# A change to a kernel

A Trainium2 kernel in raw Bass. Each change is traced through the code before it is run; then its result is given, and at the end why.

## The inputs

From the reference program:

~~~python
kernel_name = 'mk_adaln_attn_ffn_d1_seqx_r8_6bf23b'
~~~

The reference program's inputs, by name, type and shape:

~~~text
x: float32 [2, 512, 128]
cond_8: float32 [2, 8]
L0_cond_W_up: float32 [8, 256, 128]
L0_cond_b_up: float32 [8, 256]
L0_cond_W_gate: float32 [8, 256, 128]
L0_cond_b_gate: float32 [8, 256]
L0_cond_W_down: float32 [8, 128, 256]
L0_cond_b_down: float32 [8, 128]
L0_attn_Wq: float32 [128, 128]
L0_attn_bq: float32 [128]
L0_attn_Wk: float32 [128, 128]
L0_attn_bk: float32 [128]
L0_attn_Wv: float32 [128, 128]
L0_attn_bv: float32 [128]
L0_attn_Wo: float32 [128, 128]
L0_attn_bo: float32 [128]
L0_attn_conv_w: float32 [16, 16, 3]
L0_attn_conv_b: float32 [16]
L0_cond2_W_base: float32 [128, 128]
L0_cond2_b_base: float32 [128]
L0_cond2_As: float32 [8, 16, 128]
L0_cond2_Bs: float32 [8, 128, 16]
L0_ffn_wg: float32 [128, 8]
L0_ffn_w1: float32 [8, 128, 512]
L0_ffn_b1: float32 [8, 512]
L0_ffn_w2: float32 [8, 512, 128]
L0_ffn_b2: float32 [8, 128]
~~~

## The kernel

This version passes the check below. Parts that the changes do not touch are left out, as marked.

~~~python
import numpy as np
import concourse.bass as bass
from concourse import mybir
from contextlib import ExitStack
B, S, C = 2, 512, 128
H, DH, TAPS = 16, 8, 3
E, HE, HID = 8, 256, 512
T = B * S
NT = T // 128
QT = S // 128
G = 4
NG = H // G
U = G * QT
RING = 8
AHEAD = 4
TURN = 3
STAGES = 14
CAP = T // E
VW = 32
NJ = HID // 128
BQ, BK, BO, BB, CW = 0, 1, 2, 3, 4
CB = CW + H * TAPS
B1 = CB + H
WG = B1 + E * NJ
LW = WG + E
BV = LW + B
NCOLS = BV + C
WU, WGT, WD, EB = 0, HE, 2 * HE, 2 * HE + 2 * C
EW = EB + 5
ID, TRI, IO8, IP, IOTA = 0, 128, 256, 264, 272
NCONST = IOTA + E * CAP
def build(nc, cond, wexp, xT, wqkvo, lora, cols, b2row, w1, w2, consts, out):
    f32, f32r = mybir.dt.float32, mybir.dt.float32r
    u32 = mybir.dt.uint32
    ALU, ACT, AX = mybir.AluOpType, mybir.ActivationFunctionType, mybir.AxisListType
    with ExitStack() as ctx:
        def sb(name, shape, dt=f32):
            return ctx.enter_context(nc.sbuf_tensor(name, shape, dt))
        def sem(name):
            return ctx.enter_context(nc.semaphore(name))
        banks = [ctx.enter_context(nc.psum_tensor(n, [128, 512], f32))
                 for n in ("sc0", "sc1", "sc2", "sc3", "tp0", "tp1", "pvbank", "misc")]
        SC, TP, PV, MISC = banks[0:4], banks[4:6], banks[6], banks[7]
# ... lines 44 to 48 left out
        xTs = sb("xTs", [128, T])
# ... lines 50 to 52 left out
        weff = sb("weff", [128, B, 128])
        col = sb("col", [128, NCOLS])
# ... lines 55 to 57 left out
        cst = sb("cst", [128, NCONST])
        ones = sb("ones", [128, 128])
        ident, tri = cst[:, ID:ID + 128], cst[:, TRI:TRI + 128]
        RAW = sb("RAW", [128, NG, S])
        yT, q32 = RAW[:, 0:B, :], RAW[:, B, :]
        Qh = sb("Qh", [128, B, S], f32r)
        Ql = sb("Ql", [128, B, S], f32r)
        Kp = sb("Kp", [128, B, S + 2])
        V = sb("V", [128, B, QT, H, DH])
# ... lines 67 to 75 left out
        nbias = sb("nbias", [128, RING])
        Pb = sb("Pb", [128, RING, S])
        PT = sb("PT", [128, G, QT, S])
        rec = sb("rec", [128, NG, QT, G])
        O = sb("O", [128, QT, C])
        OT = sb("OT", [128, S])
        x1T = sb("x1T", [128, S])
        X1 = sb("X1", [128, NT, C])
        zT = sb("zT", [128, S])
        Zh = sb("Zh", [128, NT, C], f32r)
        Zl = sb("Zl", [128, NT, C], f32r)
        lg = sb("lg", [128, QT, E])
# ... lines 88 to 94 left out
        SR = sb("SR", [128, T])
        D = sb("D", [128, NT, T], f32r)
# ... lines 97 to 102 left out
        DT = flat[:, 0:1024]
        HT = [flat[:, 1024 + 512 * i:1536 + 512 * i].rearrange("p (j s) -> p j s", j=NJ) for i in range(2)]
        CT = flat[:, 2048:3072]
        OUT = flat[:, 3072:4096].rearrange("p (t m) -> p t m", t=NT)
# ... lines 107 to 115 left out
        def _(sp):
            sp.dma_start(condS[:, :], cond).then_inc(s["cond"], 16)
            sp.dma_start(xTs[:, :], xT).then_inc(s["xt"], 16)
            sp.wait_ge(s["cidx"], B)
            for b in range(B):
# ... lines 121 to 131 left out
        def _(pool):
            pool.memset(ones[:, :], 1.0).then_inc(s["ones"], 1)
            for b in range(B):
                pool.memset(Kp[:, b, 0:1], 0.0).then_inc(s["kpad"], 1)
                pool.memset(Kp[:, b, S + 1:S + 2], 0.0).then_inc(s["kpad"], 1)
            pool.memset(Vst[:, :, :, DH:DH + 1], 1.0).then_inc(s["vpad"], 1)
            pool.memset(Vst[:, :, :, DH + 1:VW], 0.0).then_inc(s["vpad"], 1)
            pool.wait_ge(s["cols"], 16)
            def fetch_taps(hd, o, n):
                src = col[:, CW + TAPS * o:CW + TAPS * (o + 1)] if isinstance(o, int) else \
                    col[:, bass.ds(CW + TAPS * o, TAPS)]
                pool.wait_ge(s["d"], hd)
                pool.tensor_copy(cwS[:, n, :], src).then_inc(s["cw"], 1)
            def low_half(hd, n):
                pool.wait_ge(s["cw"], hd + 3)
                pool.wait_ge(s["hi"], hd + 1)
                pool.tensor_tensor(Kl[:, n, :], kc[:, :], Kh[:, n, :].bitcast(f32), ALU.subtract)\
                    .then_inc(s["lo"], 1)
            def outer_taps(hd, b, n):
                pool.tensor_scalar(ta[:, :], Kp[:, b, 0:S], cwS[:, n, 0:1], 1.0, ALU.mult, ALU.mult)\
                    .then_inc(s["ac"], 1)
                pool.tensor_scalar(tc_[:, :], Kp[:, b, 2:S + 2], cwS[:, n, 2:3], 1.0, ALU.mult, ALU.mult)\
                    .then_inc(s["ac"], 1)
                pool.wait_ge(s["ac"], 2 * hd + 2)
                if not isinstance(hd, int) or hd >= 2:
                    pool.wait_ge(s["kc"], hd - 1)
                pool.tensor_tensor(td[:, n, :], ta[:, :], tc_[:, :], ALU.add).then_inc(s["d"], 1)
# ... lines 159 to 188 left out
        def _(act):
            act.dma_start(col[:, :], cols).then_inc(s["cols"], 16)
            act.dma_start(wq[:, :, :], wqkvo).then_inc(s["wq"], 16)
            act.dma_start(lo_w[:, :, :], lora).then_inc(s["lora"], 16)
            act.dma_start(cst[:, :], consts).then_inc(s["cst"], 16)
            def high_first(hd):
                act.wait_ge(s["kc"], hd + 1)
                act.activation(Kh[:, hd, :], kc[:, :], ACT.Copy).then_inc(s["hi"], 1)
# ... lines 197 to 199 left out
            for b in range(B):
# ... lines 201 to 212 left out
                act.wait_ge(s["qev"], b + 1)
                act.activation(Qh[:, b, :], q32[:, :], ACT.Copy).then_inc(s["qhi"], 1)
            high_first(1)
            def high_half(hd, n):
                act.wait_ge(s["kc"], hd + 1)
                act.wait_ge(s["sc"], QT * (hd - 1))
                act.activation(Kh[:, n, :], kc[:, :], ACT.Copy).then_inc(s["hi"], 1)
            def exp(n, k):
                act.wait_ge(s["mx"], n + 2)
                act.activation(Pb[:, k, :], Pb[:, k, :], ACT.Exp, bias=nbias[:, k:k + 1], scale=-1.0)\
                    .then_inc(s["ex"], 1)
            def stage_values(b, g):
                act.wait_ge(s["pv"], H * b + G * g + 1)
                src = V[:, b, :, bass.ds(G * g, G), :] if not isinstance(g, int) else \
                    V[:, b, :, G * g:G * g + G, :]
                act.activation(Vst[:, :, :, 0:DH], src, ACT.Copy).then_inc(s["vst"], 1)
            def after(b, k):
                tiles = slice(QT * b, QT * (b + 1))
                by_token = MISC[:, :].rearrange("p (t m) -> p t m", t=QT)
                if k == 4:
                    act.wait_ge(s["o2t"], b + 1)
                    act.activation(OT[:, :], MISC[:, :], ACT.Copy).then_inc(s["ote"], 1)
                elif k == 6:
                    act.wait_ge(s["xtr"], b + 1)
                    act.activation(X1[:, tiles, :], by_token, ACT.Copy).then_inc(s["xte"], 1)
                elif k == 8:
                    act.wait_ge(s["ztr"], b + 1)
                    act.activation(Zh[:, tiles, :], by_token, ACT.Copy).then_inc(s["zhi"], 1)
                elif k == 9:
                    act.wait_ge(s["nl"], b + 1)
                    act.activation(es[:, :, :], lg[:, :, :], ACT.Exp).then_inc(s["nla"], 1)
                elif k == 11:
                    act.wait_ge(s["srm"], b + 1)
                    act.activation(SR[:, S * b:S * (b + 1)], MISC[:, :], ACT.Copy).then_inc(s["sre"], 1)
            def unit(b, g, u):
                n = U * (NG * b + g) + u
                hd = H * b + G * g + u // QT
                if u % QT == 0 and (not isinstance(g, int) or hd + 2 < B * H):
                    high_half(hd + 2, (u // QT) % 2)
                if not isinstance(g, int) or n + AHEAD < U * NG * B:
                    exp(n + AHEAD, (u + AHEAD) % RING)
                if b == 1 and isinstance(g, int) and g == 0 and u >= 4:
                    after(0, u - 4)
                if u % 2 == 1:
                    act.wait_ge(s["tp"], n + 2)
                    act.activation(PT[:, u // QT % G, :, (u % QT) * 128:(u % QT + 1) * 128],
                                   TP[1][:, :].rearrange("p (k q) -> p k q", k=QT), ACT.Copy)\
                        .then_inc(s["eva"], 1)
                if u == 3:
                    stage_values(b, g)
            act.wait_ge(s["vev"], B)
            act.wait_ge(s["vpad"], 2)
            for k in range(AHEAD):
                exp(k, k)
            for u in range(TURN):
                unit(0, 0, u)
            with act.Fori(0, NG - 1) as g:
                for u in range(TURN, U + TURN):
                    unit(0, g, u)
            for u in range(TURN, U):
                unit(0, NG - 1, u)
            for u in range(U + TURN):
                unit(1, 0, u)
            with act.Fori(1, NG - 1) as g:
                for u in range(TURN, U + TURN):
                    unit(1, g, u)
            for u in range(TURN, U):
                unit(1, NG - 1, u)
            for k in range(STAGES):
# ... lines 282 to 284 left out
            for e in range(E):
                if e % 2 == 0:
# ... lines 287 to 289 left out
                    for j in range(NJ):
                        act.activation(HT[0][:, j, :], SC[2][:, j * 128:(j + 1) * 128], ACT.Relu,
                                       bias=col[:, B1 + NJ * e + j:B1 + NJ * e + j + 1]).then_inc(s["heva"], 1)
                act.wait_ge(s["eom"], e + 1)
                act.activation(EOh[:, e, :], TP[e % 2][:, 0:C], ACT.Copy).then_inc(s["eoh"], 1)
            act.wait_ge(s["cmb"], 1)
            act.activation(CT[:, 0:512], PV[:, :], ACT.Copy).then_inc(s["ctea"], 1)
        @block.vector
        def _(dve):
            dve.memset(nbias[:, 0:1], 0.0).then_inc(s["evd"], 1)
            dve.memset(nbias[:, 1:2], 0.0).then_inc(s["raw"], 1)
            dve.memset(nbias[:, 2:3], 0.0).then_inc(s["mx"], 1)
            dve.memset(spare[:, 0:2], 0.0).then_inc(s["spare"], 1)
            dve.wait_ge(s["cond"], 16)
            for b in range(B):
                dve.max(cmax[:, 8 * b:8 * b + 8], condS[:, E * b:E * b + E]).then_inc(s["cmax"], 1)
# ... lines 306 to 311 left out
            for b in range(B):
                dve.tensor_scalar(bs[:, b, :], lo_w[:, 1, :], col[:, LW + b:LW + b + 1], 2.0,
                                  ALU.mult, ALU.mult).then_inc(s["bsc"], 1)
            for b in range(B):
                dve.wait_ge(s[f"we{b}"], 16)
                dve.tensor_scalar(hb[:, b, :], we[:, b, EB:EB + 2], 0.5, None, ALU.mult).then_inc(s["hb"], 1)
            for b in range(B):
                dve.wait_ge(s["wefmm"], b + 1)
                dve.tensor_tensor(weff[:, b, :], MISC[:, 0:C], lo_w[:, 2, :], ALU.add).then_inc(s["wefe"], 1)
            def middle_tap(hd, b, o, n):
                at = CW + TAPS * o + 1
                w = col[:, at:at + 1] if isinstance(o, int) else col[:, bass.ds(at, 1)]
                dve.wait_ge(s["d"], hd + 1)
                dve.wait_ge(s["lo"], hd)
                dve.scalar_tensor_tensor(kc[:, :], Kp[:, b, 1:S + 1], w, td[:, n, :], ALU.mult, ALU.add)\
                    .then_inc(s["kc"], 1)
            for b in range(B):
# ... lines 329 to 334 left out
                for i in range(2):
                    dve.wait_ge(s["sm"], 2 * b + i + 1)
                    dve.wait_ge(s["mlp"], 4 * b + 3 + i)
                    dve.scalar_tensor_tensor(Hb[b][i], SC[2 + i][:, :], we[:, b, EB + 2 + i:EB + 3 + i],
                                             Sb_[b][i], ALU.add, ALU.mult).then_inc(s["hm"], 1)
                dve.wait_ge(s["ymm"], b + 1)
                dve.tensor_scalar(yT[:, b, :], TP[0][:, :], we[:, b, EB + 4:EB + 5], None, ALU.add)\
# ... lines 342 to 346 left out
                dve.tensor_scalar(q32[:, :], TP[1][:, :], col[:, BQ:BQ + 1], -float(DH) ** -0.5,
                                  ALU.add, ALU.mult).then_inc(s["qev"], 1)
                dve.wait_ge(s["vmm"], b + 1)
                bv = col[:, BV:BV + C].rearrange("p (h d) -> p h d", d=DH)
# ... lines 351 to 357 left out
            def maximum(n, k, o):
                cb = col[:, CB + o:CB + o + 1] if isinstance(o, int) else col[:, bass.ds(CB + o, 1)]
                dve.wait_ge(s["sc"], n + 1)
                dve.tensor_scalar(Pb[:, k, :], SC[k % 4][:, :], cb, None, ALU.subtract, ALU.min,
                                  accum_out=nbias[:, k:k + 1]).then_inc(s["mx"], 1)
            def raw_out(b, g):
                dve.wait_ge(s["pv"], H * b + G * g + G + 1)
                dst = RAW[:, g:g + 1, :] if isinstance(g, int) else RAW[:, bass.ds(g, 1), :]
                dve.tensor_copy(dst, PV[:, :].rearrange("p (a q) -> p a q", a=1)).then_inc(s["raw"], 1)
            def over_experts(a):
                return a.rearrange("p (t a) -> p t a", a=1).broadcast_to([128, QT, E])
            io8 = cst[:, IO8:IO8 + E].rearrange("p (a e) -> p a e", a=1).broadcast_to([128, QT, E])
            lmax, ssum, rs, gmax, idx, pos, keep, s1 = (r1[:, i, :] for i in range(8))
            def after(b, k):
                tiles = slice(QT * b, QT * (b + 1))
                n = [14 * b + (9 if k == 10 else 0)]
                def step(ins):
                    n[0] += 1
                    ins.then_inc(s["nr"], 1)
                    dve.wait_ge(s["nr"], n[0])
                if k < 4:
                    dve.wait_ge(s["otr"], NG * b + k + 1)
                    t = MISC[:, :].rearrange("p (j t w) -> p t j w", j=G, t=QT)
                    dve.reciprocal(rec[:, k, :, :], t[:, :, :, DH]).then_inc(s["rcp"], 1)
                    dve.wait_ge(s["rcp"], NG * b + k + 1)
                    r = rec[:, k, :, :].rearrange("p t (j a) -> p t j a", a=1)
                    dve.tensor_tensor(O[:, :, k * G * DH:(k + 1) * G * DH].rearrange("p t (j d) -> p t j d", d=DH),
                                      t[:, :, :, 0:DH], r.broadcast_to([128, QT, G, DH]), ALU.mult)\
                        .then_inc(s["on"], 1)
                elif k == 5:
                    dve.wait_ge(s["wo"], b + 1)
                    dve.scalar_tensor_tensor(x1T[:, :], MISC[:, :], col[:, BO:BO + 1], xTs[:, S * b:S * (b + 1)],
                                             ALU.add, ALU.add).then_inc(s["x1"], 1)
                elif k == 7:
                    dve.wait_ge(s["zmm"], b + 1)
                    dve.tensor_scalar(zT[:, :], MISC[:, :], col[:, BB:BB + 1], None, ALU.add).then_inc(s["zte"], 1)
                elif k == 8:
                    dve.wait_ge(s["zhi"], b + 1)
                    dve.tensor_tensor(Zl[:, tiles, :], MISC[:, :].rearrange("p (t m) -> p t m", t=QT),
                                      Zh[:, tiles, :].bitcast(f32), ALU.subtract).then_inc(s["zlo"], 1)
                elif k == 9:
                    L = MISC[:, 0:QT * E].rearrange("p (t e) -> p t e", e=E)
                    dve.wait_ge(s["lgm"], b + 1)
                    step(dve.tensor_reduce(lmax, L, AX.X, ALU.max))
                    dve.tensor_tensor(lg[:, :, :], L, over_experts(lmax), ALU.subtract).then_inc(s["nl"], 1)
                    dve.wait_ge(s["nla"], b + 1)
                    step(dve.tensor_reduce(ssum, es[:, :, :], AX.X, ALU.add))
# ... lines 405 to 409 left out
                    step(dve.tensor_reduce(idx, eq[:, :, :], AX.X, ALU.min))
                    step(dve.tensor_scalar(s1, idx, float(E), None, ALU.add))
                    dve.tensor_tensor(mask[:, tiles, :], io8, over_experts(s1), ALU.is_equal).then_inc(s["msk"], 1)
                elif k == 10:
                    dve.wait_ge(s["cum"], b + 1)
                    cum = MISC[:, 64:64 + QT * E].rearrange("p (t e) -> p t e", e=E)
                    step(dve.tensor_tensor(eq[:, :, :], cum, mask[:, tiles, :], ALU.mult))
                    step(dve.tensor_reduce(pos, eq[:, :, :], AX.X, ALU.add))
                    step(dve.tensor_scalar(keep, pos, float(CAP), None, ALU.is_le))
                    dve.tensor_tensor(gval[:, tiles], gmax, keep, ALU.mult).then_inc(s["rt"], 1)
                    step(dve.scalar_tensor_tensor(s1, idx, float(CAP), pos, ALU.mult, ALU.add))
                    step(dve.tensor_tensor(s1, s1, keep, ALU.mult))
                    dve.tensor_scalar(slot[:, tiles], s1, -1.0, None, ALU.add).then_inc(s["slt"], 1)
                    dve.wait_ge(s["slt"], b + 1)
                    for q in range(QT):
                        dve.tensor_scalar(diag[:, q, :], ident, slot[:, QT * b + q:QT * b + q + 1], None, ALU.mult)\
                            .then_inc(s["dg"], 1)
                elif k >= 11:
                    for t in {11: (0, 1), 12: (2,), 13: (3,)}.get(k, ()):
                        t += QT * b
                        dve.tensor_scalar(D[:, t, :], cst[:, IOTA:IOTA + T], slot[:, t:t + 1], None, ALU.is_equal)\
                            .then_inc(s["disp0"], 1)
            def unit(b, g, u):
                n = U * (NG * b + g) + u
                m, j = u + AHEAD, u // QT
                if not isinstance(g, int) or n + AHEAD < U * NG * B:
                    over = isinstance(g, int) and G * g + m // QT >= H
                    maximum(n + AHEAD, m % RING, G * g + m // QT - (H if over else 0))
                if b == 1 and isinstance(g, int) and g == 0 and u >= 4:
                    after(0, u - 4)
                if u % 2 == 0:
                    dve.wait_ge(s["tp"], n + 2)
                    dve.tensor_copy(PT[:, j % G, :, (u % QT) * 128:(u % QT + 1) * 128],
                                    TP[0][:, :].rearrange("p (k q) -> p k q", k=QT))\
                        .then_inc(s["evd"], 1)
                if u % QT == 2 and (not isinstance(g, int) or H * b + G * g + j + 3 < B * H):
                    over = isinstance(g, int) and G * g + j + 3 >= H
                    middle_tap(H * b + G * g + j + 3, b + 1 if over else b,
                               G * g + j + 3 - (H if over else 0), (j + 1) % 2)
                if u == U + 2:
                    if isinstance(g, int) and b:
                        dve.wait_ge(s["otr"], NG * b)
                    raw_out(b, g)
                elif u == 2 and b == 1:
                    raw_out(0, NG - 1)
            middle_tap(1, 0, 1, 1)
            for k in range(AHEAD):
                maximum(k, k, 0)
            middle_tap(2, 0, 2, 0)
            for u in range(TURN):
                unit(0, 0, u)
            with dve.Fori(0, NG - 1) as g:
                for u in range(TURN, U + TURN):
                    unit(0, g, u)
            for u in range(TURN, U):
                unit(0, NG - 1, u)
            dve.wait_ge(s["cst"], 16)
            for u in range(U + TURN):
                unit(1, 0, u)
            with dve.Fori(1, NG - 1) as g:
                for u in range(TURN, U + TURN):
                    unit(1, g, u)
            for u in range(TURN, U):
                unit(1, NG - 1, u)
            raw_out(1, NG - 1)
            for k in range(STAGES):
                after(1, k)
            dve.wait_ge(s["dsp"], 2)
            dve.tensor_copy(DT[:, 512:1024], SC[1][:, :]).then_inc(s["dted"], 1)
            dve.wait_ge(s["sre"], B)
            def spread(e):
                dve.tensor_scalar(D[:, e, :], SR[:, :], cst[:, IP + e:IP + e + 1], None, ALU.is_equal)\
                    .then_inc(s["dt2"], 1)
# ... lines 483 to 495 left out
            dve.wait_ge(s["cmb"], 2)
            dve.tensor_copy(CT[:, 512:1024], MISC[:, :]).then_inc(s["cted"], 1)
            for t in range(NT):
                dve.wait_ge(s["ftr"], t // QT + 1)
                bank = SC[t // QT]
                dve.scalar_tensor_tensor(OUT[:, t, :], bank[:, (t % QT) * 128:(t % QT + 1) * 128],
                                         gval[:, t:t + 1], X1[:, t, :], ALU.mult, ALU.add).then_inc(s["fo"], 1)
        @block.tensor
        def _(pe):
            pe.wait_ge(s["lora"], 16)
            for b in range(B):
                pe.wait_ge(s["bsc"], b + 1)
                if b:
                    pe.wait_ge(s["wefe"], b)
                pe.matmul(MISC[:, 0:C], lo_w[:, 0, :], bs[:, b, :], start=True, stop=True).then_inc(s["wefmm"], 1)
            pe.wait_ge(s["xt"], 16)
            pe.wait_ge(s["wq"], 16)
            for b in range(B):
# ... lines 514 to 525 left out
                for i in range(2):
                    pe.wait_ge(s["hm"], 2 * b + i + 1)
                    mm = pe.matmul(TP[0][:, :], we[:, b, WD + i * C:WD + (i + 1) * C], Hb[b][i],
                                   start=(i == 0), stop=(i == 1))
                mm.then_inc(s["ymm"], 1)
                pe.wait_ge(s["yev"], b + 1)
                if b:
                    pe.wait_ge(s["kev"], b)
                pe.matmul(PV[:, :], wq[:, 1, :], yT[:, b, :], start=True, stop=True).then_inc(s["kmm"], 1)
                if b:
                    pe.wait_ge(s["qev"], b)
                pe.matmul(TP[1][:, :], wq[:, 0, :], yT[:, b, :], start=True, stop=True).then_inc(s["qmm"], 1)
                if b == 0:
                    pe.wait_ge(s["wefe"], B)
                else:
                    pe.wait_ge(s["vev"], b)
                for k in range(QT):
                    mm = pe.matmul(MISC[:, k * 128:(k + 1) * 128], yT[:, b, k * 128:(k + 1) * 128], wq[:, 2, :],
                                   start=True, stop=True)
                mm.then_inc(s["vmm"], 1)
            def scores(n, hd, b, u):
                k, q = u % 4, u % QT
                qh, ql = Qh[:, b, q * 128:(q + 1) * 128], Ql[:, b, q * 128:(q + 1) * 128]
                h2 = (u // QT) % 2
                if q == 0:
                    pe.wait_ge(s["hi"], hd + 1)
                    pe.wait_ge(s["lo"], hd + 1)
                pe.wait_ge(s["mx"], n - 2)
                pe.matmul(SC[k][:, :], ql, Kh[:, h2, :], start=True, stop=False)
                pe.matmul(SC[k][:, :], qh, Kl[:, h2, :], start=False, stop=False)
                pe.matmul(SC[k][:, :], qh, Kh[:, h2, :], start=False, stop=True).then_inc(s["sc"], 1)
            def outputs(hd, j, gi):
                pe.wait_ge(s["evd"], 2 * hd + 3)
                pe.wait_ge(s["eva"], 2 * hd + 3)
                if j == 0:
                    pe.wait_ge(s["vst"], gi + 1)
                    pe.wait_ge(s["raw"], gi + 1)
                for k in range(QT):
                    for t in range(QT):
                        mm = pe.matmul(PV[32 * t:32 * t + VW, 128 * j:128 * (j + 1)], Vst[:, k, j, :],
                                       PT[:, j, k, 128 * t:128 * (t + 1)], start=(k == 0), stop=(k == QT - 1))
                mm.then_inc(s["pv"], 1)
            def after(b, k):
                def turn(src, name):
                    for q in range(QT):
                        mm = pe.transpose(MISC[:, q * 128:(q + 1) * 128], src(q), ident)
                    mm.then_inc(s[name], 1)
                if k < 4:
                    if k:
                        pe.wait_ge(s["on"], NG * b + k)
                    elif b:
                        pe.wait_ge(s["sre"], b)
                    pe.wait_ge(s["raw"], NG * (b + 1) + 1)
                    turn(lambda j: RAW[:, k, j * 128:(j + 1) * 128], "otr")
                elif k == 4:
                    pe.wait_ge(s["on"], NG * (b + 1))
                    turn(lambda q: O[:, q, :], "o2t")
                elif k == 5:
                    pe.wait_ge(s["ote"], b + 1)
                    pe.matmul(MISC[:, :], wq[:, 3, :], OT[:, :], start=True, stop=True).then_inc(s["wo"], 1)
                elif k == 6:
                    pe.wait_ge(s["x1"], b + 1)
                    turn(lambda q: x1T[:, q * 128:(q + 1) * 128], "xtr")
                elif k == 7:
                    pe.wait_ge(s["xte"], b + 1)
                    pe.matmul(MISC[:, :], weff[:, b, :], x1T[:, :], start=True, stop=True).then_inc(s["zmm"], 1)
                elif k == 8:
                    pe.wait_ge(s["zte"], b + 1)
                    turn(lambda q: zT[:, q * 128:(q + 1) * 128], "ztr")
                elif k == 9:
                    pe.wait_ge(s["zlo"], b + 1)
                    for q in range(QT):
                        mm = pe.matmul(MISC[:, q * E:(q + 1) * E], zT[:, q * 128:(q + 1) * 128],
                                       col[:, WG:WG + E], start=True, stop=True)
                    mm.then_inc(s["lgm"], 1)
                elif k == 10:
                    pe.wait_ge(s["msk"], b + 1)
                    for q in range(QT):
                        t = QT * b + q
                        for p in range(t + 1):
                            mm = pe.matmul(MISC[:, 64 + q * E:64 + (q + 1) * E], ones[:, :] if p < t else tri,
                                           mask[:, p, :], start=(p == 0), stop=(p == t))
                    mm.then_inc(s["cum"], 1)
                elif k == 11:
                    pe.wait_ge(s["dg"], QT * (b + 1))
                    pe.matmul(MISC[:, :], ones[:, :], diag, start=True, stop=True).then_inc(s["srm"], 1)
            def unit(b, g, u):
                gi = NG * b + g
                n, m = U * gi + u, u + AHEAD
                if not isinstance(g, int) or n + AHEAD < U * NG * B:
                    over = isinstance(g, int) and G * g + m // QT >= H
                    scores(n + AHEAD, H * b + G * g + m // QT, b + 1 if over else b, m)
                pe.wait_ge(s["ex"], n + 2)
                pe.wait_ge(s["evd" if u % 2 == 0 else "eva"], (U // 2) * gi + u // 2 + 1)
                for k in range(QT):
                    mm = pe.transpose(TP[u % 2][:, k * 128:(k + 1) * 128],
                                      Pb[:, u % RING, k * 128:(k + 1) * 128], ident)
                mm.then_inc(s["tp"], 1)
                if u % QT == 1 and not (isinstance(g, int) and b + g == 0 and u == 1):
                    outputs(H * b + G * g + u // QT - 1, (u // QT - 1) % G, gi - (1 if u == 1 else 0))
                if b == 1 and isinstance(g, int) and g == 0 and u >= 3:
                    after(0, u - 3)
            pe.wait_ge(s["cst"], 16)
            pe.wait_ge(s["ones"], 1)
            pe.wait_ge(s["hm"], 2 * B)
            pe.transpose(TP[0][:, 0:128], ones[:, :], ident).then_inc(s["tp"], 1)
            pe.transpose(TP[0][:, 128:256], ones[:, :], ident).then_inc(s["pv"], 1)
            for k in range(AHEAD):
                if k == 0:
                    pe.wait_ge(s["qhi"], B)
                    pe.wait_ge(s["qlo"], B)
# ... lines 637 to 641 left out
                pe.matmul(SC[k][:, :], qh, Kl[:, 0, :], start=False, stop=False)
                pe.matmul(SC[k][:, :], qh, Kh[:, 0, :], start=False, stop=True).then_inc(s["sc"], 1)
            for u in range(TURN):
                unit(0, 0, u)
            with pe.Fori(0, NG - 1) as g:
                for u in range(TURN, U + TURN):
                    unit(0, g, u)
            for u in range(TURN, U):
                unit(0, NG - 1, u)
            for u in range(U + TURN):
                unit(1, 0, u)
            with pe.Fori(1, NG - 1) as g:
                for u in range(TURN, U + TURN):
                    unit(1, g, u)
            for u in range(TURN, U):
                unit(1, NG - 1, u)
            outputs(B * H - 1, G - 1, B * NG - 1)
            for k in range(STAGES):
                after(1, k)
            for h in range(2):
                for t in range(NT):
# ... lines 663 to 666 left out
                    mm = pe.matmul(SC[h][:, :], Zh[:, t, :], D[:, t, 512 * h:512 * (h + 1)],
                                   start=False, stop=(t == NT - 1))
                mm.then_inc(s["dsp"], 1)
            def up(e):
                pe.wait_ge(s["dtea"], 1)
                pe.wait_ge(s["dted"], 1)
                if e >= 2:
                    pe.wait_ge(s[("heva", "hevd")[e % 2]], NJ * (e // 2))
                for j in range(NJ):
                    mm = pe.matmul(SC[2 + e % 2][:, j * 128:(j + 1) * 128], w1s[:, e, j * 128:(j + 1) * 128],
                                   DT[:, e * CAP:(e + 1) * CAP], start=True, stop=True)
                mm.then_inc(s["hmm"], 1)
            def down(e):
                pe.wait_ge(s[("heva", "hevd")[e % 2]], NJ * (e // 2 + 1))
                if e >= 2:
                    pe.wait_ge(s["eol"], e - 1)
                bank = TP[e % 2][:, 0:C]
                pe.matmul(bank, ones[0:1, :], b2s[0:1, e * C:(e + 1) * C], start=True, stop=False)
                for j in range(NJ):
                    mm = pe.matmul(bank, HT[e % 2][:, j, :], w2s[:, e, j, :], start=False, stop=(j == NJ - 1))
                mm.then_inc(s["eom"], 1)
            def combine(e):
                pe.wait_ge(s["eol"], e + 1)
                pe.wait_ge(s["dt2"], e + 1)
                for h, bank in enumerate((PV, MISC)):
                    pe.matmul(bank[:, :], EOl[:, e, :], D[:, e, 512 * h:512 * (h + 1)], start=(e == 0), stop=False)
                    mm = pe.matmul(bank[:, :], EOh[:, e, :], D[:, e, 512 * h:512 * (h + 1)],
                                   start=False, stop=(e == E - 1))
                    if e == E - 1:
                        mm.then_inc(s["cmb"], 1)
            pe.wait_ge(s["w1"], 16)
            pe.wait_ge(s["w2"], 16)
            pe.wait_ge(s["b2"], 16)
            pe.wait_ge(s["sre"], B)
            up(0)
            for e in range(E):
# ... lines 703 to 714 left out
def kernel(**a):
# ... lines 716 to 753 left out
    args = [nc.dram_tensor(k, v.shape, mybir.dt.from_np(v.dtype), kind="ExternalInput").ap()
            for k, v in arrays.items()]
    out = nc.dram_tensor("out", (T, C), mybir.dt.float32, kind="ExternalOutput").ap()
# ... lines 757 to 760 left out
~~~

## The check

Each version is built for the chip and then run in the instruction-level simulator with its race detector on. The run must end, and the outputs must be finite and agree with the reference within bounds. A version can fail by a data race, a semaphore race, a deadlock, NaN or inf, wrong values, a read of memory that it has not written, or a refusal by the build. The simulator fills memory that was never written with NaN and refuses most reads of bytes that still belong to an earlier tile.

## Change 1, to the kernel above

~~~diff
--- before.py
+++ after.py
@@ -13,8 +13,11 @@
 U = G * QT
 RING = 8
 AHEAD = 4
-TURN = 3
-STAGES = 14
+TURN = 5
+STAGES = 10
+AT_PE = {(0, 5): 0, (0, 7): 1, (0, 9): 2, (0, 11): 3, (0, 13): 4, (1, 0): 5, (NG - 1, 5): 6, (NG - 1, 8): 7}
+AT_ACT = {(0, 6): 0, (0, 10): 2, (0, 14): 4, (1, 1): 5, (NG - 1, 10): 7}
+AT_DVE = {(0, 8): 1, (0, 12): 3, (0, 15): 4, (1, 1): 5, (NG - 1, 6): 6, (NG - 1, 8): 8, (NG - 1, 11): 9}
 CAP = T // E
 VW = 32
 NJ = HID // 128
@@ -58,8 +61,9 @@
         cst = sb("cst", [128, NCONST])
         ones = sb("ones", [128, 128])
         ident, tri = cst[:, ID:ID + 128], cst[:, TRI:TRI + 128]
-        RAW = sb("RAW", [128, NG, S])
-        yT, q32 = RAW[:, 0:B, :], RAW[:, B, :]
+        RAW = sb("RAW", [128, S])
+        q32 = RAW
+        yT = sb("yT", [128, B, S])
         Qh = sb("Qh", [128, B, S], f32r)
         Ql = sb("Ql", [128, B, S], f32r)
         Kp = sb("Kp", [128, B, S + 2])
@@ -76,12 +80,11 @@
         nbias = sb("nbias", [128, RING])
         Pb = sb("Pb", [128, RING, S])
         PT = sb("PT", [128, G, QT, S])
-        rec = sb("rec", [128, NG, QT, G])
+        rec = sb("rec", [128, QT, G])
         O = sb("O", [128, QT, C])
         OT = sb("OT", [128, S])
-        x1T = sb("x1T", [128, S])
+        x1T, zT = yT[:, 0, :], yT[:, 1, :]
         X1 = sb("X1", [128, NT, C])
-        zT = sb("zT", [128, S])
         Zh = sb("Zh", [128, NT, C], f32r)
         Zl = sb("Zl", [128, NT, C], f32r)
         lg = sb("lg", [128, QT, E])
@@ -229,37 +232,37 @@
             def after(b, k):
                 tiles = slice(QT * b, QT * (b + 1))
                 by_token = MISC[:, :].rearrange("p (t m) -> p t m", t=QT)
-                if k == 4:
+                if k == 0:
                     act.wait_ge(s["o2t"], b + 1)
                     act.activation(OT[:, :], MISC[:, :], ACT.Copy).then_inc(s["ote"], 1)
-                elif k == 6:
+                elif k == 2:
                     act.wait_ge(s["xtr"], b + 1)
                     act.activation(X1[:, tiles, :], by_token, ACT.Copy).then_inc(s["xte"], 1)
-                elif k == 8:
+                elif k == 4:
                     act.wait_ge(s["ztr"], b + 1)
                     act.activation(Zh[:, tiles, :], by_token, ACT.Copy).then_inc(s["zhi"], 1)
-                elif k == 9:
+                elif k == 5:
                     act.wait_ge(s["nl"], b + 1)
                     act.activation(es[:, :, :], lg[:, :, :], ACT.Exp).then_inc(s["nla"], 1)
-                elif k == 11:
+                elif k == 7:
                     act.wait_ge(s["srm"], b + 1)
                     act.activation(SR[:, S * b:S * (b + 1)], MISC[:, :], ACT.Copy).then_inc(s["sre"], 1)
             def unit(b, g, u):
                 n = U * (NG * b + g) + u
                 hd = H * b + G * g + u // QT
-                if u % QT == 0 and (not isinstance(g, int) or hd + 2 < B * H):
-                    high_half(hd + 2, (u // QT) % 2)
-                if not isinstance(g, int) or n + AHEAD < U * NG * B:
-                    exp(n + AHEAD, (u + AHEAD) % RING)
-                if b == 1 and isinstance(g, int) and g == 0 and u >= 4:
-                    after(0, u - 4)
                 if u % 2 == 1:
                     act.wait_ge(s["tp"], n + 2)
                     act.activation(PT[:, u // QT % G, :, (u % QT) * 128:(u % QT + 1) * 128],
                                    TP[1][:, :].rearrange("p (k q) -> p k q", k=QT), ACT.Copy)\
                         .then_inc(s["eva"], 1)
+                if not isinstance(g, int) or n + AHEAD < U * NG * B:
+                    exp(n + AHEAD, (u + AHEAD) % RING)
+                if u % QT == 0 and (not isinstance(g, int) or hd + 2 < B * H):
+                    high_half(hd + 2, (u // QT) % 2)
                 if u == 3:
                     stage_values(b, g)
+                if b == 1 and isinstance(g, int):
+                    after(0, AT_ACT.get((g, u)))
             act.wait_ge(s["vev"], B)
             act.wait_ge(s["vpad"], 2)
             for k in range(AHEAD):
@@ -268,14 +271,14 @@
                 unit(0, 0, u)
             with act.Fori(0, NG - 1) as g:
                 for u in range(TURN, U + TURN):
-                    unit(0, g, u)
+                    unit(0, g + u // U, u % U)
             for u in range(TURN, U):
                 unit(0, NG - 1, u)
             for u in range(U + TURN):
-                unit(1, 0, u)
+                unit(1, u // U, u % U)
             with act.Fori(1, NG - 1) as g:
                 for u in range(TURN, U + TURN):
-                    unit(1, g, u)
+                    unit(1, g + u // U, u % U)
             for u in range(TURN, U):
                 unit(1, NG - 1, u)
             for k in range(STAGES):
@@ -299,6 +302,7 @@
             dve.memset(nbias[:, 0:1], 0.0).then_inc(s["evd"], 1)
             dve.memset(nbias[:, 1:2], 0.0).then_inc(s["raw"], 1)
             dve.memset(nbias[:, 2:3], 0.0).then_inc(s["mx"], 1)
+            dve.memset(nbias[:, 3:4], 0.0).then_inc(s["on"], 1)
             dve.memset(spare[:, 0:2], 0.0).then_inc(s["spare"], 1)
             dve.wait_ge(s["cond"], 16)
             for b in range(B):
@@ -361,41 +365,46 @@
                 dve.tensor_scalar(Pb[:, k, :], SC[k % 4][:, :], cb, None, ALU.subtract, ALU.min,
                                   accum_out=nbias[:, k:k + 1]).then_inc(s["mx"], 1)
             def raw_out(b, g):
-                dve.wait_ge(s["pv"], H * b + G * g + G + 1)
-                dst = RAW[:, g:g + 1, :] if isinstance(g, int) else RAW[:, bass.ds(g, 1), :]
-                dve.tensor_copy(dst, PV[:, :].rearrange("p (a q) -> p a q", a=1)).then_inc(s["raw"], 1)
+                dve.wait_ge(s["pv"], H * b + G * g + 1)
+                dve.wait_ge(s["otr"], NG * b + g)
+                dve.tensor_copy(RAW[:, :], PV[:, :]).then_inc(s["raw"], 1)
+            def normalise(b, g):
+                dve.wait_ge(s["otr"], NG * b + g + 1)
+                t = MISC[:, :].rearrange("p (j t w) -> p t j w", j=G, t=QT)
+                dve.reciprocal(rec[:, :, :], t[:, :, :, DH]).then_inc(s["rcp"], 1)
+                dve.wait_ge(s["rcp"], NG * b + g)
+                r = rec[:, :, :].rearrange("p t (j a) -> p t j a", a=1)
+                if isinstance(g, int):
+                    at = (g - 1) % NG * G * DH
+                    dst = O[:, :, at:at + G * DH]
+                else:
+                    dst = O[:, :, bass.ds(G * DH * (g - 1), G * DH)]
+                dve.tensor_tensor(dst.rearrange("p t (j d) -> p t j d", d=DH),
+                                  t[:, :, :, 0:DH], r.broadcast_to([128, QT, G, DH]), ALU.mult)\
+                    .then_inc(s["on"], 1)
             def over_experts(a):
                 return a.rearrange("p (t a) -> p t a", a=1).broadcast_to([128, QT, E])
             io8 = cst[:, IO8:IO8 + E].rearrange("p (a e) -> p a e", a=1).broadcast_to([128, QT, E])
             lmax, ssum, rs, gmax, idx, pos, keep, s1 = (r1[:, i, :] for i in range(8))
             def after(b, k):
                 tiles = slice(QT * b, QT * (b + 1))
-                n = [14 * b + (9 if k == 10 else 0)]
+                n = [14 * b + (9 if k == 6 else 0)]
                 def step(ins):
                     n[0] += 1
                     ins.then_inc(s["nr"], 1)
                     dve.wait_ge(s["nr"], n[0])
-                if k < 4:
-                    dve.wait_ge(s["otr"], NG * b + k + 1)
-                    t = MISC[:, :].rearrange("p (j t w) -> p t j w", j=G, t=QT)
-                    dve.reciprocal(rec[:, k, :, :], t[:, :, :, DH]).then_inc(s["rcp"], 1)
-                    dve.wait_ge(s["rcp"], NG * b + k + 1)
-                    r = rec[:, k, :, :].rearrange("p t (j a) -> p t j a", a=1)
-                    dve.tensor_tensor(O[:, :, k * G * DH:(k + 1) * G * DH].rearrange("p t (j d) -> p t j d", d=DH),
-                                      t[:, :, :, 0:DH], r.broadcast_to([128, QT, G, DH]), ALU.mult)\
-                        .then_inc(s["on"], 1)
-                elif k == 5:
+                if k == 1:
                     dve.wait_ge(s["wo"], b + 1)
-                    dve.scalar_tensor_tensor(x1T[:, :], MISC[:, :], col[:, BO:BO + 1], xTs[:, S * b:S * (b + 1)],
+                    dve.scalar_tensor_tensor(x1T, MISC[:, :], col[:, BO:BO + 1], xTs[:, S * b:S * (b + 1)],
                                              ALU.add, ALU.add).then_inc(s["x1"], 1)
-                elif k == 7:
+                elif k == 3:
                     dve.wait_ge(s["zmm"], b + 1)
-                    dve.tensor_scalar(zT[:, :], MISC[:, :], col[:, BB:BB + 1], None, ALU.add).then_inc(s["zte"], 1)
-                elif k == 8:
+                    dve.tensor_scalar(zT, MISC[:, :], col[:, BB:BB + 1], None, ALU.add).then_inc(s["zte"], 1)
+                elif k == 4:
                     dve.wait_ge(s["zhi"], b + 1)
                     dve.tensor_tensor(Zl[:, tiles, :], MISC[:, :].rearrange("p (t m) -> p t m", t=QT),
                                       Zh[:, tiles, :].bitcast(f32), ALU.subtract).then_inc(s["zlo"], 1)
-                elif k == 9:
+                elif k == 5:
                     L = MISC[:, 0:QT * E].rearrange("p (t e) -> p t e", e=E)
                     dve.wait_ge(s["lgm"], b + 1)
                     step(dve.tensor_reduce(lmax, L, AX.X, ALU.max))
@@ -410,7 +419,7 @@
                     step(dve.tensor_reduce(idx, eq[:, :, :], AX.X, ALU.min))
                     step(dve.tensor_scalar(s1, idx, float(E), None, ALU.add))
                     dve.tensor_tensor(mask[:, tiles, :], io8, over_experts(s1), ALU.is_equal).then_inc(s["msk"], 1)
-                elif k == 10:
+                elif k == 6:
                     dve.wait_ge(s["cum"], b + 1)
                     cum = MISC[:, 64:64 + QT * E].rearrange("p (t e) -> p t e", e=E)
                     step(dve.tensor_tensor(eq[:, :, :], cum, mask[:, tiles, :], ALU.mult))
@@ -424,9 +433,8 @@
                     for q in range(QT):
                         dve.tensor_scalar(diag[:, q, :], ident, slot[:, QT * b + q:QT * b + q + 1], None, ALU.mult)\
                             .then_inc(s["dg"], 1)
-                elif k >= 11:
-                    for t in {11: (0, 1), 12: (2,), 13: (3,)}.get(k, ()):
-                        t += QT * b
+                elif k in (8, 9):
+                    for t in range(QT * b + 2 * (k - 8), QT * b + 2 * (k - 7)):
                         dve.tensor_scalar(D[:, t, :], cst[:, IOTA:IOTA + T], slot[:, t:t + 1], None, ALU.is_equal)\
                             .then_inc(s["disp0"], 1)
             def unit(b, g, u):
@@ -435,8 +443,8 @@
                 if not isinstance(g, int) or n + AHEAD < U * NG * B:
                     over = isinstance(g, int) and G * g + m // QT >= H
                     maximum(n + AHEAD, m % RING, G * g + m // QT - (H if over else 0))
-                if b == 1 and isinstance(g, int) and g == 0 and u >= 4:
-                    after(0, u - 4)
+                if b == 1 and isinstance(g, int):
+                    after(0, AT_DVE.get((g, u)))
                 if u % 2 == 0:
                     dve.wait_ge(s["tp"], n + 2)
                     dve.tensor_copy(PT[:, j % G, :, (u % QT) * 128:(u % QT + 1) * 128],
@@ -446,12 +454,11 @@
                     over = isinstance(g, int) and G * g + j + 3 >= H
                     middle_tap(H * b + G * g + j + 3, b + 1 if over else b,
                                G * g + j + 3 - (H if over else 0), (j + 1) % 2)
-                if u == U + 2:
-                    if isinstance(g, int) and b:
-                        dve.wait_ge(s["otr"], NG * b)
-                    raw_out(b, g)
-                elif u == 2 and b == 1:
-                    raw_out(0, NG - 1)
+                if not (isinstance(g, int) and b + g == 0):
+                    if u == 2:
+                        raw_out(b, g)
+                    elif u == 4:
+                        normalise(b, g)
             middle_tap(1, 0, 1, 1)
             for k in range(AHEAD):
                 maximum(k, k, 0)
@@ -460,18 +467,19 @@
                 unit(0, 0, u)
             with dve.Fori(0, NG - 1) as g:
                 for u in range(TURN, U + TURN):
-                    unit(0, g, u)
+                    unit(0, g + u // U, u % U)
             for u in range(TURN, U):
                 unit(0, NG - 1, u)
             dve.wait_ge(s["cst"], 16)
             for u in range(U + TURN):
-                unit(1, 0, u)
+                unit(1, u // U, u % U)
             with dve.Fori(1, NG - 1) as g:
                 for u in range(TURN, U + TURN):
-                    unit(1, g, u)
+                    unit(1, g + u // U, u % U)
             for u in range(TURN, U):
                 unit(1, NG - 1, u)
-            raw_out(1, NG - 1)
+            raw_out(1, NG)
+            normalise(1, NG)
             for k in range(STAGES):
                 after(1, k)
             dve.wait_ge(s["dsp"], 2)
@@ -565,48 +573,51 @@
                         mm = pe.matmul(PV[32 * t:32 * t + VW, 128 * j:128 * (j + 1)], Vst[:, k, j, :],
                                        PT[:, j, k, 128 * t:128 * (t + 1)], start=(k == 0), stop=(k == QT - 1))
                 mm.then_inc(s["pv"], 1)
+            def turn(src, name):
+                for q in range(QT):
+                    mm = pe.transpose(MISC[:, q * 128:(q + 1) * 128], src(q), ident)
+                mm.then_inc(s[name], 1)
+            def by_token(b, g):
+                pe.wait_ge(s["on"], NG * b + g)
+                if b and not isinstance(g, int):
+                    pe.wait_ge(s["nl"], 1)
+                elif b and g:
+                    pe.wait_ge(s["sre" if g == NG else "nl"], 1)
+                pe.wait_ge(s["raw"], NG * b + g + 1)
+                turn(lambda j: RAW[:, j * 128:(j + 1) * 128], "otr")
             def after(b, k):
-                def turn(src, name):
-                    for q in range(QT):
-                        mm = pe.transpose(MISC[:, q * 128:(q + 1) * 128], src(q), ident)
-                    mm.then_inc(s[name], 1)
-                if k < 4:
-                    if k:
-                        pe.wait_ge(s["on"], NG * b + k)
-                    elif b:
-                        pe.wait_ge(s["sre"], b)
-                    pe.wait_ge(s["raw"], NG * (b + 1) + 1)
-                    turn(lambda j: RAW[:, k, j * 128:(j + 1) * 128], "otr")
-                elif k == 4:
-                    pe.wait_ge(s["on"], NG * (b + 1))
+                if k == 0:
+                    pe.wait_ge(s["on"], NG * (b + 1) + 1)
                     turn(lambda q: O[:, q, :], "o2t")
-                elif k == 5:
+                elif k == 1:
                     pe.wait_ge(s["ote"], b + 1)
                     pe.matmul(MISC[:, :], wq[:, 3, :], OT[:, :], start=True, stop=True).then_inc(s["wo"], 1)
-                elif k == 6:
+                elif k == 2:
                     pe.wait_ge(s["x1"], b + 1)
                     turn(lambda q: x1T[:, q * 128:(q + 1) * 128], "xtr")
-                elif k == 7:
+                elif k == 3:
                     pe.wait_ge(s["xte"], b + 1)
-                    pe.matmul(MISC[:, :], weff[:, b, :], x1T[:, :], start=True, stop=True).then_inc(s["zmm"], 1)
-                elif k == 8:
+                    pe.matmul(MISC[:, :], weff[:, b, :], x1T, start=True, stop=True).then_inc(s["zmm"], 1)
+                elif k == 4:
                     pe.wait_ge(s["zte"], b + 1)
                     turn(lambda q: zT[:, q * 128:(q + 1) * 128], "ztr")
-                elif k == 9:
+                elif k == 5:
                     pe.wait_ge(s["zlo"], b + 1)
                     for q in range(QT):
                         mm = pe.matmul(MISC[:, q * E:(q + 1) * E], zT[:, q * 128:(q + 1) * 128],
                                        col[:, WG:WG + E], start=True, stop=True)
                     mm.then_inc(s["lgm"], 1)
-                elif k == 10:
+                elif k == 6:
                     pe.wait_ge(s["msk"], b + 1)
+                    if b == 0:
+                        pe.wait_ge(s["on"], 2 * NG)
                     for q in range(QT):
                         t = QT * b + q
                         for p in range(t + 1):
                             mm = pe.matmul(MISC[:, 64 + q * E:64 + (q + 1) * E], ones[:, :] if p < t else tri,
                                            mask[:, p, :], start=(p == 0), stop=(p == t))
                     mm.then_inc(s["cum"], 1)
-                elif k == 11:
+                elif k == 7:
                     pe.wait_ge(s["dg"], QT * (b + 1))
                     pe.matmul(MISC[:, :], ones[:, :], diag, start=True, stop=True).then_inc(s["srm"], 1)
             def unit(b, g, u):
@@ -623,13 +634,16 @@
                 mm.then_inc(s["tp"], 1)
                 if u % QT == 1 and not (isinstance(g, int) and b + g == 0 and u == 1):
                     outputs(H * b + G * g + u // QT - 1, (u // QT - 1) % G, gi - (1 if u == 1 else 0))
-                if b == 1 and isinstance(g, int) and g == 0 and u >= 3:
-                    after(0, u - 3)
+                if u == 3 and not (isinstance(g, int) and b + g == 0):
+                    by_token(b, g)
+                if b == 1 and isinstance(g, int):
+                    after(0, AT_PE.get((g, u)))
             pe.wait_ge(s["cst"], 16)
             pe.wait_ge(s["ones"], 1)
             pe.wait_ge(s["hm"], 2 * B)
             pe.transpose(TP[0][:, 0:128], ones[:, :], ident).then_inc(s["tp"], 1)
             pe.transpose(TP[0][:, 128:256], ones[:, :], ident).then_inc(s["pv"], 1)
+            pe.transpose(TP[0][:, 256:384], ones[:, :], ident).then_inc(s["otr"], 1)
             for k in range(AHEAD):
                 if k == 0:
                     pe.wait_ge(s["qhi"], B)
@@ -645,17 +659,18 @@
                 unit(0, 0, u)
             with pe.Fori(0, NG - 1) as g:
                 for u in range(TURN, U + TURN):
-                    unit(0, g, u)
+                    unit(0, g + u // U, u % U)
             for u in range(TURN, U):
                 unit(0, NG - 1, u)
             for u in range(U + TURN):
-                unit(1, 0, u)
+                unit(1, u // U, u % U)
             with pe.Fori(1, NG - 1) as g:
                 for u in range(TURN, U + TURN):
-                    unit(1, g, u)
+                    unit(1, g + u // U, u % U)
             for u in range(TURN, U):
                 unit(1, NG - 1, u)
             outputs(B * H - 1, G - 1, B * NG - 1)
+            by_token(1, NG)
             for k in range(STAGES):
                 after(1, k)
             for h in range(2):
~~~

### Trace

1. Hunks in order.
 - Constants: `TURN` 3→5, `STAGES` 14→10, tables `AT_PE`, `AT_ACT`, `AT_DVE`.
 - SBUF: `RAW` shrinks to [128,S] and is also `q32`; `yT` becomes its own tensor; `rec` loses its group dimension; `x1T`, `zT` become rows of `yT`.
 - ACT: `after` renumbered; `unit` reordered to PT copy, exp, `high_half`, `stage_values`, `after`; loops call `unit(b, g + u // U, u % U)`.
 - DVE: one more memset, giving `on` 1; `raw_out` moves to u=2 with new waits; new `normalise` at u=4; `after` renumbered; tail calls `raw_out(1, NG)`, `normalise(1, NG)`.
 - PE: new `by_token` at u=3 (MISC, `otr`); `after` by table; a third prologue transpose gives `otr` 1; tail `by_token(1, NG)`.

2. Space and names. `RAW` falls from 8 KiB to 2 KiB per partition, `yT` adds 4 KiB, `x1T` and `zT` drop 2 KiB each, `rec` shrinks. The total goes down. Every printed use of `q32` is `q32[:, :]` and of `yT` is `yT[:, b, ...]`, both valid on the new objects.

3. Can the single-slot `RAW`/PV/MISC ring lose a turn? Let r = NG*b+g, from 1 to 8. Starting values are `raw`=1, `otr`=1, `on`=1, `pv`=1.
 - `raw_out` r waits `pv` ≥ 4r+1 and `otr` ≥ r. For r=1 that is pv 5 (four heads) and the prologue `otr`. It leaves `raw` = r+1.
 - `by_token` r waits `on` ≥ r and `raw` ≥ r+1, and leaves `otr` = r+1.
 - `normalise` r waits `otr` ≥ r+1, `rcp` ≥ r, and leaves `on` = r+1.
 - Middle, r=4 (b=1, g=0): pv 17, otr 4, raw 5, on 4→5. Last, r=8: pv 33 = 32 heads+1, otr 8, raw 9, on 8→9.
 `RAW` is rewritten only after the transposes that read it; `rec` is rewritten only after `on` of the former turn, through `by_token`. PV is protected by `outputs`, whose j=0 waits `raw` ≥ gi+1, the copy numbered gi. These counts agree.

4. The first writes of `RAW` follow its life as `q32`. PE waits `qhi` ≥ B and `qlo` ≥ B before any scores, and `raw_out(0,1)` needs pv 5, which is downstream. For MISC at `by_token(0,1)`, the earlier contents are the V product. PE's `outputs` waited `vst`, whose ACT producer follows `act.wait_ge(s["vev"], B)`. Ordered.

5. Does the memset `nbias[:, 3:4]` clash with `maximum(3)`? Both are DVE; many DVE instructions, with waits, lie between, among them the wait on `wefmm`, which PE raises behind its wait on `bsc`, which DVE raises after the memset. The bias is then read by ACT after `mx` ≥ 5, which follows the later write.

6. `O` indices. `normalise(0,g)` in the loop has g = g'+1 for g'=0,1,2, columns 32*(g-1) = 0, 32, 64. `normalise(1,0)` is static: (-1)%4*32 = 96. For b=1: static g=1 gives 0, loop g=2,3 gives 32, 64, tail g=4 gives 96. All stay within 128.
 Can `normalise(1,1)` overwrite `O` before batch 0's `o2t` reads it? It waits `otr` ≥ 6, from PE unit (1,3); `o2t` was issued at PE (0,5). The Trainium skill (TensorE) states that matmuls complete in program order, and a transpose is a matmul, so `otr` 6 covers it.

7. MISC during batch 1, by PE position:
 - (0,3) `by_token` r=4 waits on 4; (0,5) `o2t` waits on ≥ 5, so `normalise(1,0)` has read MISC.
 - (0,7) waits `ote`, (0,9) `x1`, (0,11) `xte`, (0,13) `zte`, (1,0) `zlo`; `zlo` itself follows `zhi`. Each is the last reader's increment.
 - (1,3) `by_token` r=5 waits `nl` ≥ 1, raised by the subtraction that reads `L`. Lines 405 to 409 of the DVE stage are left out; whether they read `L` again is not visible.
 - (3,5) `cum` waits `msk` and `on` ≥ 8; `normalise(1,3)` is r=7, leaving 8.
 - (3,8) `srm` waits `dg` ≥ 4, after the DVE read of `cum`.
 - tail `by_token(1,4)` waits `sre` ≥ 1, ACT's read of `srm`. Then `after(1,0)` waits `on` ≥ 9.
 No printed read is left unprotected, so no bank overlap appears.

8. Could the three tables form a cycle? DVE unit n needs PE's scores of unit n; PE unit n needs DVE/ACT evacuations of n-2 and exp from ACT unit n-4.
 - DVE (0,4) `on` → PE (0,5) → ACT (0,6) → PE (0,7) → DVE (0,8), before its copy → PE (0,9) → ACT (0,10) → PE (0,11) → DVE (0,12) → PE (0,13) → ACT (0,14) → DVE (0,15) → PE (1,0) → DVE (1,1) ↔ ACT (1,1).
 - At (1,1) DVE raises `nl` then waits `nla`; ACT first does its copy (PE transposes of unit 1, which do not need DVE unit 1) and exp, whose `mx` is already raised by `maximum` before `after`. It closes.
 - (3,5) PE → (3,6) DVE → (3,8) PE → (3,10) ACT. All forward.

9. Ring waits inside a unit: PE u=1 outputs → DVE u=2 `raw_out` → PE u=3 → DVE u=4. DVE u=2 also runs `middle_tap`, waiting `lo`, hence `high_half` in ACT u=0. ACT u=0 now does exp first, needing `mx` of DVE u=0, which needs PE scores at u=0; those need `hi` for head j+1, produced four units earlier. ACT u=3 `stage_values` waits pv from PE u=1, and PE u=5 waits its `vst`. No backward edge. The Pool loop is left out in part; its printed waits are `d`, `cw`, `hi`, `ac`, `kc`, none of them altered in meaning.

10. Loop bounds with `TURN` 5. A dynamic trip runs u=5..15 of group g and u=0..4 of g+1. At g+1=3, u=2: `middle_tap` head 12+0+3 = 15, within the batch; u=4: `maximum` column 12+2 = 14. Static u=6 of group 3 gives 16 and takes the `over` branch. At b=1, u=4, `high_half(31)`, the last head. Ring slots, `k` and `h2` are unchanged because 16 is a multiple of 8 and 4 groups of heads keep parity. The PE condition on `u == 1` now passes gi-1 with j=3, where gi is unused.

11. `after(0, None)`: PE and ACT compare with `==`; DVE uses `k == 6` and `k in (8, 9)`, so None does nothing. Every table key with g=0, with g=1 and u ≤ 4, or with g=3 and u ≥ 5 falls in a static unit, so each stage runs once. `nr` starts at 9 for k=6, as k=5 leaves it. D tiles: k=8 gives 0,1 and k=9 gives 2,3, plus 4b. `STAGES` 10 covers all.

12. Aliases `x1T`/`zT`: the q, k and v products read `yT` in the PE prologue, complete before `wo`, which precedes the write. For batch 1, `x1T` is written after `wo` 2, behind batch 0's `zmm` on PE; `zT` after `zmm` 2, behind batch 0's `lgm`. Ordered by PE completion.

13. Operands: `normalise` has one PSUM tensor input and a 3-free-dimension pattern; the dynamic `bass.ds` moves only the start offset. Each is a legal form for DVE.

14. Weighing: no printed line fails. The riskiest access is the `by_token(1,1)` write to MISC, closed by `pe.wait_ge(s["sre" if g == NG else "nl"], 1)` as far as the shown reads go; the residue is the unseen DVE lines and the builder's handling of the dynamic slice. The forecast is a pass.

Verdict before the run: it passes the check (chance of passing: 83 in 100).

### Result

The version passed the check.

## Why change 1 passed

A near version failed with a data race:

~~~text
PsumBankConflict: PSUM bank conflict (core 0): PE WRITE(misc) and the earlier DVE READ(misc) both use PSUM bank 7, partitions 0-31, and nothing orders them: the earlier instruction is DVE instruction #284 and engine PE is only synchronized with DVE instructions through #280.
Prior Instruction I-1688 : DVE TensorTensor out=[dt.float32@O_set:R[DVE_tmp_1693][[512, 128], [128, 4], [1, 32]]] in=[dt.float32@misc_set:[[512, 128], [32, 4], [128, 4], [1, 8]], dt.float32@rec_set:[[16, 128], [1, 16], [0, 8]]] op=AluOpType.mult  update:S[s_on]++1
[cut]
~~~

From that version to this one:

~~~diff
--- before.py
+++ after.py
@@ -610,4 +610,6 @@
                 elif k == 6:
                     pe.wait_ge(s["msk"], b + 1)
+                    if b == 0:
+                        pe.wait_ge(s["on"], 2 * NG)
                     for q in range(QT):
                         t = QT * b + q
~~~

The weakest place is the batch-0 `cum` matmul into MISC. Here `AT_PE` puts stage 6 at (3, 5), between batch 1's `by_token` at u=3 and the next one, while `normalise` at DVE u=4 may still be reading MISC.

`pe.wait_ge(s["msk"], b + 1)` does not help: that increment comes from DVE unit (1, 1), long before. The added `pe.wait_ge(s["on"], 2 * NG)` does. The memset sets `on` to 1 and turn r = NG*b+g raises it to r+1. `normalise(1, 3)` is r=7, so 8 means that its multiply has finished reading MISC.

The near version lacks exactly this wait. Its message names the multiply: DVE TensorTensor reading `misc` and `rec`, `op=AluOpType.mult`, updating `s_on`, with an `O` destination offset in a register, which fits the `bass.ds` form in the loop. The PE write is not named; given the differing lines it is likely the `cum` matmul.

The rule comes from the message and the PSUM page: engines touching one bank and quadrant must be ordered, even at different columns. In the original kernel all batch-0 stages ran before batch 1's stages used MISC, in one chain of waits.

The trace in hindsight. The forecast was right. Step 7 decided it: it took MISC writer by writer and closed (3,5) with `on` ≥ 8, "r=7, leaving 8", which recounts correctly and is the wait that the near version lacks. Step 14 ranked `by_token(1,1)` as riskiest, where `nl` guards. 

Two points rested on left-out lines: step 7's later reads of `L`, and step 11's `nr` value of 9, of which four steps are printed. Step 9 also left part of the Pool loop unseen. The pass settles these doubts for the simulator, along with the dynamic slice; a chip run is not run.

To carry over. When stages sharing one PSUM bank are interleaved with a recurring user of that bank, check that each stage's PE write has a wait that covers the newest reader; a wait for its own data input may not.
